# A change to a kernel

A Trainium2 kernel in raw Bass. Each change is traced through the code before it is run; then its result is given, and at the end why.

## The inputs

From the reference program:

~~~python
kernel_name = 'mk_seq_postln_d1_jaxref_r4_318cc2'
_drawn_inputs = setup_inputs
def setup_inputs(seed: int=0):
    np.random.seed(seed)
    _w = jnp.asarray
    def _L0_attn_setup():
        import jax, jax.numpy as jnp
        import numpy as np
        key = jax.random.key(seed)
        ks = jax.random.split(key, 5)
        B, S, D = (1, 1024, 512)
        H, Dh = (16, 128)
        scale = 1.0 / np.sqrt(D).astype(np.float32)
        return {'x': jax.random.normal(ks[0], (B, S, D), dtype=jnp.float32), 'W_K': jax.random.normal(ks[1], (H, Dh, D), dtype=jnp.float32) * scale, 'W_Q': jax.random.normal(ks[2], (H, Dh, D), dtype=jnp.float32) * scale, 'W_V': jax.random.normal(ks[3], (H, Dh, D), dtype=jnp.float32) * scale, 'W_O': jax.random.normal(ks[4], (D, H * Dh), dtype=jnp.float32) * scale}
    _L0_attn_in = _L0_attn_setup()
    def _L0_ffn_setup():
        import jax, jax.numpy as jnp
        import numpy as np
        B, T = (1, 128)
        DIM = 512
        MOE_INTER = 352
        N_EXPERTS = 64
        TOPK = 6
        N_SHARED = 2
        SHARED_INTER = N_SHARED * MOE_INTER
        CAPACITY = 128
        ROUTE_SCALE = 1.0
        key = jax.random.key(seed)
        ks = jax.random.split(key, 8)
        def w(k, shape, fan_in):
            return jax.random.normal(k, shape, jnp.float32) * fan_in ** (-0.5)
        return {'x': jax.random.normal(ks[0], (B, T, DIM), jnp.float32), 'gate_w': w(ks[1], (N_EXPERTS, DIM), DIM), 'w1': w(ks[2], (N_EXPERTS, MOE_INTER, DIM), DIM), 'w2': w(ks[3], (N_EXPERTS, DIM, MOE_INTER), MOE_INTER), 'w3': w(ks[4], (N_EXPERTS, MOE_INTER, DIM), DIM), 'sw1': w(ks[5], (SHARED_INTER, DIM), DIM), 'sw2': w(ks[6], (DIM, SHARED_INTER), SHARED_INTER), 'sw3': w(ks[7], (SHARED_INTER, DIM), DIM)}
    _L0_ffn_in = _L0_ffn_setup()
    _d = {'L0_attn_x': _L0_attn_in['x'], 'L0_attn_W_K': _L0_attn_in['W_K'], 'L0_attn_W_Q': _L0_attn_in['W_Q'], 'L0_attn_W_V': _L0_attn_in['W_V'], 'L0_attn_W_O': _L0_attn_in['W_O'], 'L0_ffn_gate_w': _L0_ffn_in['gate_w'], 'L0_ffn_w1': _L0_ffn_in['w1'], 'L0_ffn_w2': _L0_ffn_in['w2'], 'L0_ffn_w3': _L0_ffn_in['w3'], 'L0_ffn_sw1': _L0_ffn_in['sw1'], 'L0_ffn_sw2': _L0_ffn_in['sw2'], 'L0_ffn_sw3': _L0_ffn_in['sw3']}
    _x0 = _d['L0_attn_x']
    _d['L0_attn_x'] = jax.random.normal(jax.random.fold_in(jax.random.key(seed), 1), (1, 2048, 512), dtype=_x0.dtype)
    del _x0
    return _d
def setup_inputs(seed=0):
    import zlib
    import numpy as np
    out = dict(_drawn_inputs(seed))
    spreads = {}
    factors = {}
    for name, (base, spread) in spreads.items():
        noise = np.random.default_rng([zlib.crc32(name.encode()), seed]).standard_normal(out[name].shape)
        drawn = base * np.exp(spread * noise) if base else spread * noise
        out[name] = jnp.asarray(drawn.astype(out[name].dtype))
    for name, factor in factors.items():
        out[name] = (out[name] * factor).astype(out[name].dtype)
    return out
~~~

## The kernel

This version passes the check below. Parts that the changes do not touch are left out, as marked.

~~~python
from contextlib import ExitStack
import numpy as np
import concourse.bass as bass
from concourse import mybir
P = 128
F32 = mybir.dt.float32
F32R = mybir.dt.float32r
BF16 = mybir.dt.bfloat16
I32 = mybir.dt.int32
U32 = mybir.dt.uint32
ALU = mybir.AluOpType
ACT = mybir.ActivationFunctionType
AX_X = mybir.AxisListType.X
SEQ, DM, HEADS, DH = 2048, 512, 16, 128
EXPERTS, INTER, TOPK, CAPACITY = 64, 352, 6, 128
SHARED_PARTS = 2
EPS = 1e-5
MASKED = -1.0e10
LOG_LEAST = -87.3365
DT = DM // P
CHUNK = 512
CHUNKS = SEQ // CHUNK
RPC = CHUNK // P
TILES = SEQ // P
PAIRS = HEADS // 2
SCALE = float(1.0 / np.sqrt(np.float32(DH)))
INTER_TILES = [(0, 128), (128, 128), (256, 96)]
SLOTS = EXPERTS * CAPACITY
PASSES = ((0, 0), (0, 1), (1, 0))
def after(i, per, k):
    return i * per + (per + k)
def wait_apart(eng, waited, sem, value):
    eng.wait_ge(sem, value)
    eng.sem_inc(waited, 1)
def split_x(nc, xT, x_parts):
    with ExitStack() as ctx:
        raw = ctx.enter_context(nc.sbuf_tensor("x_raw", [P, CHUNKS, DT * CHUNK], F32))
        hi = ctx.enter_context(nc.sbuf_tensor("x_split_hi", [P, CHUNKS, DT * CHUNK], F32R))
        lo = ctx.enter_context(nc.sbuf_tensor("x_split_lo", [P, CHUNKS, DT * CHUNK], F32R))
        loaded = [ctx.enter_context(nc.semaphore(f"x_loaded{c}")) for c in range(CHUNKS)]
        hi_made = ctx.enter_context(nc.semaphore("x_hi_made"))
        lo_made = ctx.enter_context(nc.semaphore("x_lo_made"))
        stored = ctx.enter_context(nc.semaphore("x_parts_stored"))
        block = ctx.enter_context(nc.Block())
        @block.sync
        def _(sp):
            for c in range(CHUNKS):
                sp.dma_start(raw[:, c], xT[c]).then_inc(loaded[c], 16)
            for c in range(CHUNKS):
                sp.wait_ge(hi_made, c + 1)
                sp.dma_start(x_parts[c, 0], hi[:, c].bitcast(F32)).then_inc(stored, 16)
                sp.wait_ge(lo_made, c + 1)
                sp.dma_start(x_parts[c, 1], lo[:, c].bitcast(F32)).then_inc(stored, 16)
            sp.wait_ge(stored, 16 * 2 * CHUNKS)
        @block.scalar
        def _(act):
            for c in range(CHUNKS):
                act.wait_ge(loaded[c], 16)
                nc.scalar.activation(hi[:, c], raw[:, c], ACT.Copy).then_inc(hi_made, 1)
        @block.vector
        def _(dve):
            for c in range(CHUNKS):
                dve.wait_ge(loaded[c], 16)
                dve.wait_ge(hi_made, c + 1)
                nc.vector.tensor_tensor(lo[:, c], raw[:, c], hi[:, c].bitcast(F32),
                                        ALU.subtract).then_inc(lo_made, 1)
def attention_plan():
    units = [(h, c) for c in range(CHUNKS) for h in range(2)]
    plan = []
    AHEAD = 2
    def tiles_of(u):
        h, c = units[u]
        n = RPC * (c + 1)
        steps = [("turn", h, c, j) for j in range(min(AHEAD, n))]
        for j in range(n):
            if j + AHEAD < n:
                steps.append(("turn", h, c, j + AHEAD))
            steps.append(("pv", h, c, j))
        return steps
    for u in range(len(units) + 1):
        if u < len(units):
            h, c = units[u]
            if h == 0:
                plan.append(("proj", c))
        behind = tiles_of(u - 1) if u else []
        rows = [("row", *units[u], r) for r in range(RPC)] if u < len(units) else []
        per = -(-len(behind) // RPC)
        for r in range(RPC):
            if rows:
                plan.append(rows[r])
            if u and r == RPC - 1:
                plan.append(("norm", *units[u - 1]))
            plan += behind[r * per:(r + 1) * per]
            if u and r == 0:
                plan.append(("inverse", *units[u - 1]))
        if u:
            plan.append(("out", *units[u - 1]))
    return plan
def attention(nc, x_parts, w_qkv, z_dram, gathered_x):
    plan = attention_plan()
    BANKS = 4
    TURNS = 3
    jobs = []
    for step in plan:
        if step[0] == "proj":
            c = step[1]
            jobs += [("q", c, 0), ("k", c, 0), ("q", c, 1), ("k", c, 1), ("v", c, 0), ("v", c, 1)]
        if step[0] == "row":
            _, h, c, r = step
            jobs += [("s", h, c, r, kc) for kc in range(c + 1)]
        if step[0] == "norm":
            jobs.append(step)
    assert len(jobs) % BANKS == 0
    job_at = {job: n for n, job in enumerate(jobs)}
    turn_at = {s: n for n, s in enumerate(s for s in plan if s[0] == "turn")}
    pv_at = {("turn", *s[1:]): n for n, s in enumerate(s for s in plan if s[0] == "pv")}
    unit_at = {s[1:]: n for n, s in enumerate(s for s in plan if s[0] == "norm")}
    units = list(unit_at)
    turns = list(turn_at)
    n_jobs, n_turns, n_units = len(jobs), len(turns), len(unit_at)
    scores_jobs = [j for j in jobs if j[0] == "s"]
    proj_jobs = [j for j in jobs if j[0] in "qkv"]
    exp_at = {j: n for n, j in enumerate(scores_jobs)}
    proj_at = {j: n for n, j in enumerate(proj_jobs)}
    rows = [s[1:] for s in plan if s[0] == "row"]
    row_at = {s: n for n, s in enumerate(rows)}
    n_exp, n_proj, n_rows = len(scores_jobs), len(proj_jobs), len(rows)
    w_load_steps = [("proj", 1), ("proj", 2), ("row", 0, CHUNKS - 1, 2), ("row", 0, CHUNKS - 1, 3)]
    w_split_steps = [("row", 0, CHUNKS - 1, 1), ("row", 0, CHUNKS - 1, 2),
                     ("row", 1, CHUNKS - 1, 1), ("row", 1, CHUNKS - 1, 2)]
    def widths(c, r, kc):
        used = CHUNK if kc < c else (r + 1) * P
        return used, max(used, 2 * P)
    with ExitStack() as ctx:
        def sb(name, shape, dt):
            return ctx.enter_context(nc.sbuf_tensor(name, shape, dt))
        def ps(name, shape, dt=F32):
            return ctx.enter_context(nc.psum_tensor(name, shape, dt))
        def sem(name):
            return ctx.enter_context(nc.semaphore(name))
        x_sb = sb("x_sb", [P, 2, DT, CHUNK], F32R)
        w_raw = sb("w_raw", [P, 2, 6 * DH], F32)
        w_sb = [sb(f"w_{n}", [P, DT, 6 * DH], F32R) for n in ("hi", "lo")]
# ... lines 144 to 162 left out
        bank = ps("bank", [P, BANKS, CHUNK])
# ... lines 164 to 169 left out
        x_in = sem("x_in")
        w_in = [sem(f"w_in{n}") for n in range(2)]
        w_hi_made = sem("w_hi_made")
        w_split = sem("w_split")
        job_ready = sem("job_ready")
        proj_hi = sem("proj_hi")
        proj_lo = sem("proj_lo")
# ... lines 177 to 179 left out
        exp_done = sem("exp_done")
# ... lines 181 to 186 left out
        spread_done = sem("spread_done")
# ... lines 188 to 191 left out
        def ring_back(n):
            if n >= TURNS:
                return TURNS
            last = max(m for m in range(n_turns) if m % TURNS == n)
            return n + n_turns - last
        def proj_dst(part, job):
            kind, c, m = job
            if kind == "q":
                return q_sb[part][:, m, :]
            if kind == "k":
                return k_sb[part][:, m, c * CHUNK:(c + 1) * CHUNK]
            t = c * RPC + 2 * m
            return v_sb[part][:, t:t + 2, :].rearrange("p t n -> p (t n)")
        @block.gpsimd
        def _(pool):
            nc.gpsimd.memset(zeros[:], 0.0).then_inc(pool_const, 1)
            nc.gpsimd.memset(ident[:], 0.0).then_inc(const_step, 1)
            nc.gpsimd.memset(causal_bf[:], 0.0).then_inc(const_step, 1)
            pool.wait_ge(const_step, 2)
            nc.gpsimd.affine_select(out=ident[:], in_=ident[:], compare_op=ALU.not_equal, fill=1.0,
                                    base=0, pattern=[[-1, P]], channel_multiplier=1).then_inc(pool_const, 1)
            nc.gpsimd.affine_select(out=causal_bf[:], in_=causal_bf[:], compare_op=ALU.is_ge, fill=MASKED,
                                    base=0, pattern=[[-1, P]], channel_multiplier=1).then_inc(pool_const, 1)
        @block.sync
        def _(sp):
            sp.wait_ge(pool_const, 3)
            zero_src = zeros[:, :].rearrange("p (a n) -> p a n", a=1).to_broadcast([P, DM // P, P])
            for dt in range(2):
                sp.dma_start(w_raw[:, dt], w_qkv[0, dt]).then_inc(w_in[dt % 2], 16)
            for dt in range(2, DT):
                sp.wait_ge(w_split, dt - 1)
                sp.dma_start(w_raw[:, dt % 2], w_qkv[0, dt]).then_inc(w_in[dt % 2], 16)
            def load_x(c):
                sp.dma_start(x_sb[:, 0].bitcast(F32), x_parts[c, 0].rearrange("p (t n) -> p t n", t=DT)).then_inc(x_in, 16)
                sp.dma_start(x_sb[:, 1].bitcast(F32), x_parts[c, 1].rearrange("p (t n) -> p t n", t=DT)).then_inc(x_in, 16)
            load_x(0)
            with sp.Fori(0, PAIRS) as i:
                for step in plan:
                    if step[0] == "proj":
                        c = step[1]
                        sp.wait_ge(job_ready, after(i, n_jobs, job_at["v", c, 1] + 1))
                        if c < CHUNKS - 1:
                            load_x(c + 1)
                        for n in range(EXPERTS // PAIRS // CHUNKS):
                            e = i * (EXPERTS // PAIRS) + (c * (EXPERTS // PAIRS // CHUNKS) + n)
                            sp.dma_start(gathered_x[bass.ds(e, 1)].rearrange("a p (t n) -> (a p) t n", n=P),
                                         zero_src).then_inc(zero_out, 16)
                    if step == ("row", 1, CHUNKS - 1, 0):
                        load_x(0)
                    if step in w_load_steps:
                        dt = w_load_steps.index(step)
                        sp.wait_ge(w_split, i * DT + (DT + dt - 1))
                        sp.dma_start(w_raw[:, dt % 2], w_qkv[bass.ds((i + 1) % PAIRS, 1), dt]
                                     .rearrange("a p n -> (a p) n")).then_inc(w_in[dt % 2], 16)
            sp.wait_ge(x_in, 32 * (CHUNKS * PAIRS + 1))
            sp.wait_ge(zero_out, 16 * EXPERTS)
        @block.scalar
        def _(act):
            act.wait_ge(pool_const, 3)
            nc.scalar.activation(ident_bf[:], ident[:], ACT.Copy).then_inc(act_const, 1)
            def split_w(base, pieces=range(DT)):
                for dt in pieces:
                    act.wait_ge(w_in[dt % 2], base * (16 // 2) + (16 * (dt // 2) + 16))
                    nc.scalar.activation(w_sb[0][:, dt], w_raw[:, dt % 2], ACT.Copy).then_inc(w_hi_made, 1)
            split_w(0)
            act.sem_inc(exp_done, n_exp)
            act.sem_inc(spread_done, n_units)
            for n in range(2):
                act.sem_inc(z_out[n], 8 * n_units)
            with act.Fori(0, PAIRS) as i:
                def project(c):
                    for job in [j for j in proj_jobs if j[1] == c]:
                        act.wait_ge(job_ready, after(i, n_jobs, job_at[job] + 1))
                        src = bank[:, job_at[job] % BANKS]
                        nc.scalar.activation(proj_dst(0, job), src, ACT.Copy).then_inc(proj_hi, 1)
                def exp(h, c, r, kc):
                    row, u = row_at[h, c, r], unit_at[h, c]
                    if kc == 0:
                        act.wait_ge(bias_done, i * n_rows + (row + 1))
                        act.wait_ge(diag_done, after(i, n_units, u - 1))
                    used, _ = widths(c, r, kc)
                    nc.scalar.activation(probs[:, u % 2, r, kc * CHUNK:kc * CHUNK + used],
                                         bank[:, job_at["s", h, c, r, kc] % BANKS, 0:used], ACT.Exp,
                                         bias=neg_max[:, row % 2:row % 2 + 1], scale=SCALE,
                                         accum_out=sums[:, u % 2, r, kc:kc + 1]).then_inc(exp_done, 1)
                def turn(s):
                    n = turn_at[s]
                    lo_col = max(0, s[3] - RPC * s[2]) * P
                    act.wait_ge(turn_ready, i * n_turns + (n + 1))
                    act.wait_ge(pv_done, after(i, n_turns, n - ring_back(n) + 1))
                    nc.scalar.activation(pT_sb[0][:, n % TURNS, lo_col:], turned[:, n % TURNS, lo_col:],
                                         ACT.Copy).then_inc(turn_hi, 1)
                def store_z(u):
                    h, c = units[u]
                    dst = z_dram[c * RPC:(c + 1) * RPC, :, bass.ds(i * 2 + h, 1), :].rearrange("t p a n -> p (t a) n")
                    act.dma_start(dst, z_sb[:, u % 2].rearrange("p (t n) -> p t n", n=P)).then_inc(z_out[u % 2], 16)
                late = []
                for step in plan:
                    if step[0] != "turn" and step[0] != "pv":
                        for bank_of_row in late:
                            exp(*bank_of_row)
                        late = []
                    if step[0] == "proj":
                        project(step[1])
                    if step[0] == "row":
                        late = [(*step[1:], kc) for kc in range(step[2] + 1)]
                    if step[0] == "turn":
# ... lines 299 to 313 left out
            for n in range(2):
                act.wait_ge(z_out[n], 8 * n_units * (PAIRS + 1))
        @block.vector
        def _(dve):
            nc.vector.memset(spread_sb[:], 1.0).then_inc(dve_const, 1)
            dve.wait_ge(dve_const, 1)
            nc.vector.tensor_copy(ones[:], spread_sb[:, 0:P]).then_inc(dve_const, 1)
            dve.sem_inc(proj_lo, n_proj)
            dve.sem_inc(turn_lo, n_turns)
            dve.sem_inc(diag_done, n_units)
            dve.sem_inc(z_done, n_units)
            def split_w(base, pieces=range(DT)):
                for dt in pieces:
                    dve.wait_ge(w_hi_made, base + (dt + 1))
                    nc.vector.tensor_tensor(w_sb[1][:, dt], w_raw[:, dt % 2], w_sb[0][:, dt].bitcast(F32),
                                            ALU.subtract).then_inc(w_split, 1)
            split_w(0)
            dve.wait_ge(pool_const, 3)
            with dve.Fori(0, PAIRS) as i:
                def project(c):
                    for job in [j for j in proj_jobs if j[1] == c]:
                        dve.wait_ge(proj_hi, i * n_proj + (proj_at[job] + 1))
                        nc.vector.tensor_tensor(proj_dst(1, job), bank[:, job_at[job] % BANKS],
                                                proj_dst(0, job).bitcast(F32), ALU.subtract).then_inc(proj_lo, 1)
                def maxima(h, c, r):
                    row = row_at[h, c, r]
                    first = exp_at["s", h, c, r, 0]
                    if row >= 2:
                        h2, c2, r2 = rows[row - 2]
                        dve.wait_ge(exp_done, after(i, n_exp, exp_at["s", h2, c2, r2, c2] + 1))
                    else:
                        dve.wait_ge(exp_done, after(i, n_exp, 0))
                    for kc in range(c + 1):
                        job = ("s", h, c, r, kc)
                        used, _ = widths(c, r, kc)
                        dve.wait_ge(job_ready, after(i, n_jobs, job_at[job] + 1))
                        dst = max_part[:, row % 2, kc:kc + 1]
                        nc.vector.reduce_max(dst, bank[:, job_at[job] % BANKS, 0:used],
                                             axis=AX_X).then_inc(part_done, 1)
                    dve.wait_ge(part_done, i * n_exp + (first + c + 1))
                    nc.vector.reduce_max(row_max[:, row % 2:row % 2 + 1], max_part[:, row % 2, 0:c + 1],
                                         axis=AX_X).then_inc(max_done, 1)
                    dve.wait_ge(max_done, i * n_rows + (row + 1))
                    nc.vector.tensor_scalar(neg_max[:, row % 2:row % 2 + 1], row_max[:, row % 2:row % 2 + 1],
                                            -SCALE, None, ALU.mult).then_inc(bias_done, 1)
                def inverse(h, c):
# ... lines 360 to 369 left out
                    mark.then_inc(sum_step, 1)
                    dve.wait_ge(sum_step, i * (3 * n_units) + (3 * u + 3))
                    for r in range(RPC):
                        mark = nc.vector.scalar_tensor_tensor(diag[1][:, r], ident[:], inv[:, u % 2, r:r + 1],
                                                              diag[0][:, r].bitcast(F32), ALU.mult, ALU.subtract)
                    mark.then_inc(diag_done, 1)
                for step in plan:
                    if step[0] == "proj":
                        project(step[1])
                    if step[0] == "row":
                        maxima(*step[1:])
                    if step[0] == "turn":
# ... lines 382 to 389 left out
                    if step[0] == "out":
# ... lines 391 to 393 left out
                        dve.wait_ge(spread_done, after(i, n_units, u + 1))
                        dve.wait_ge(z_out[u % 2], i * (8 * n_units) + (8 * n_units + 16 * (u // 2)))
                        nc.vector.tensor_tensor(z_sb[:, u % 2], z_ps[:], spread_sb[:], ALU.mult).then_inc(z_done, 1)
                    if step in w_split_steps:
                        split_w(i * DT + DT, [w_split_steps.index(step)])
        @block.tensor
        def _(pe):
            pe.sem_inc(job_ready, n_jobs)
            pe.sem_inc(pv_done, n_turns)
            pe.wait_ge(pool_const, 3)
            pe.wait_ge(act_const, 1)
            pe.wait_ge(dve_const, 2)
            pe.wait_ge(w_split, DT)
            with pe.Fori(0, PAIRS) as i:
                def take(n):
                    m = n - BANKS
                    old = jobs[m]
                    back = 0 if m >= 0 else 1
                    if old[0] == "s":
                        pe.wait_ge(exp_done, after(i, n_exp, exp_at[old] + 1 - back * n_exp))
                    elif old[0] == "norm":
                        pe.wait_ge(spread_done, after(i, n_units, unit_at[old[1:]] + 1 - back * n_units))
                    else:
                        pe.wait_ge(proj_lo, after(i, n_proj, proj_at[old] + 1 - back * n_proj))
                    return bank[:, n % BANKS]
                def project(c):
                    pe.wait_ge(x_in, i * (32 * CHUNKS) + (32 * c + 32))
                    if c == 0:
                        pe.wait_ge(w_split, i * DT + DT)
                    for h in range(2):
                        for kind in range(2):
                            job = ("qk"[kind], c, h)
                            dst = take(job_at[job])
                            cols = slice((2 * h + kind) * DH, (2 * h + kind + 1) * DH)
                            for dt in range(DT):
                                for a, b in PASSES:
                                    mark = nc.tensor.matmul(dst, w_sb[a][:, dt, cols], x_sb[:, b, dt, :],
                                                            start=(dt == 0 and (a, b) == PASSES[0]),
                                                            stop=(dt == DT - 1 and (a, b) == PASSES[-1]))
                            mark.then_inc(job_ready, 1)
                    for half in range(2):
                        dst = take(job_at["v", c, half])
                        for t in range(2):
                            rows_ = slice((2 * half + t) * P, (2 * half + t + 1) * P)
                            for dt in range(DT):
                                for a, b in PASSES:
                                    mark = nc.tensor.matmul(dst[:, t * 2 * DH:(t + 1) * 2 * DH],
                                                            x_sb[:, a, dt, rows_], w_sb[b][:, dt, 4 * DH:],
                                                            start=(dt == 0 and (a, b) == PASSES[0]),
                                                            stop=(dt == DT - 1 and (a, b) == PASSES[-1]))
                        mark.then_inc(job_ready, 1)
                def scores(h, c, r):
                    if r == 0:
                        pe.wait_ge(proj_lo, after(i, n_proj, proj_at["k", c, h] + 1))
                    for kc in range(c + 1):
                        n = job_at["s", h, c, r, kc]
                        dst = take(n)
                        used, width = widths(c, r, kc)
                        for a, b in PASSES:
                            mark = nc.tensor.matmul(dst[:, 0:width], q_sb[a][:, h, r * P:(r + 1) * P],
                                                    k_sb[b][:, h, kc * CHUNK:kc * CHUNK + width],
                                                    start=(a, b) == PASSES[0], stop=(a, b) == PASSES[-1])
                            if kc == c and (a, b) == PASSES[0]:
                                nc.tensor.matmul(dst[:, r * P:(r + 1) * P], ident_bf[:], causal_bf[:],
                                                 start=False, stop=False, skip_group_check=True)
                        mark.then_inc(job_ready, 1)
# ... lines 460 to 470 left out
                def value(s):
                    _, h, c, j = s
                    n = turn_at["turn", h, c, j]
                    first = max(0, j - RPC * c)
                    if j == 0:
                        pe.wait_ge(z_done, after(i, n_units, unit_at[h, c]))
                        pe.wait_ge(proj_lo, after(i, n_proj, proj_at["v", c, 1] + 1))
                    pe.wait_ge(turn_lo, after(i, n_turns, n + 1))
                    for a, b in PASSES:
                        mark = nc.tensor.matmul(z_ps[:, first * P:], v_sb[a][:, j, h * DH:(h + 1) * DH],
                                                pT_sb[b][:, n % TURNS, first * P:],
                                                start=(j == 0 and (a, b) == PASSES[0]),
                                                stop=(j == RPC * (c + 1) - 1 and (a, b) == PASSES[-1]),
                                                skip_group_check=True)
                    mark.then_inc(pv_done, 1)
                for step in plan:
                    if step[0] == "proj":
                        project(step[1])
                    if step[0] == "row":
                        scores(*step[1:])
                    if step[0] == "turn":
                        turn(step)
                    if step[0] == "pv":
                        value(step)
                    if step[0] == "norm":
                        dst = take(job_at[step])
                        pe.wait_ge(diag_done, after(i, n_units, unit_at[step[1:]] + 1))
                        for part in range(2):
                            mark = nc.tensor.matmul(dst, ones[:], diag[part][:].rearrange("p r n -> p (r n)"),
                                                    start=part == 0, stop=part == 1)
                        mark.then_inc(job_ready, 1)
def project_and_route(nc, z_dram, w_o, gate_w, x_rows, x1_dram, x1T_parts, gathered_x, routes):
    slot_of, gate_of = routes
    BIG = 1 << 20
    with ExitStack() as ctx:
        def sb(name, shape, dt=F32):
            return ctx.enter_context(nc.sbuf_tensor(name, shape, dt))
        def ps(name, shape, dt=F32):
            return ctx.enter_context(nc.psum_tensor(name, shape, dt))
        def sem(name):
            return ctx.enter_context(nc.semaphore(name))
        NB = 2
# ... lines 513 to 565 left out
        x_in = [sem(f"xr_in{n}") for n in range(NB)]
# ... lines 567 to 589 left out
        STEPS = 27
        @block.gpsimd
        def _(pool):
            nc.gpsimd.memset(ident[:], 0.0).then_inc(pool_step, 1)
            nc.gpsimd.memset(before_bf[:], 1.0).then_inc(pool_step, 1)
            nc.gpsimd.iota(iota_i[:], pattern=[[1, EXPERTS]], base=0, channel_multiplier=0).then_inc(pool_const, 1)
            pool.wait_ge(pool_step, 2)
            nc.gpsimd.affine_select(out=ident[:], in_=ident[:], compare_op=ALU.not_equal, fill=1.0,
                                    base=0, pattern=[[-1, P]], channel_multiplier=1).then_inc(pool_const, 1)
            nc.gpsimd.affine_select(out=before_bf[:], in_=before_bf[:], compare_op=ALU.is_gt, fill=0.0,
                                    base=0, pattern=[[1, P]], channel_multiplier=-1).then_inc(pool_const, 1)
            flat = gathered_x.rearrange("e c d -> (e c) d")
            last_slot = nc.gpsimd.to_reg(SLOTS - 1)
            pool.sem_inc(rows_left, NB)
            with pool.Fori(0, TILES // NB) as i:
                for b in range(NB):
                    wait_apart(pool, waited, placed, after(i, NB, b + 1))
                    for k in range(TOPK):
                        nc.gpsimd.indirect_dma_start(
                            flat, bass.IndirectOffsetOnAxis(ap=slot[:, b, k:k + 1], axis=0), x1[:, b], None,
                            bounds_check=last_slot, oob_is_err=False).then_inc(moved, 16)
                    pool.wait_ge(moved, (i * NB + (b + 1)) * (16 * TOPK))
                    pool.sem_inc(rows_left, 1)
# ... lines 613 to 650 left out
        def _(act):
            for h in range(HEADS):
                act.wait_ge(wo_in[h % 2], 16 * (h // 2) + 16)
                nc.scalar.activation(wo[0][:, h], wo_raw[:, h % 2], ACT.Copy).then_inc(wo_hi, 1)
            def split(i, b):
                act.wait_ge(z_in[b], i * 16 + 16)
                act.wait_ge(out_ready, after(i, NB, b - 1))
                nc.scalar.activation(z[0][:, b], z_raw[:, b], ACT.Copy).then_inc(z_hi, 1)
            def tiles(i, last):
                for b in range(NB):
                    if b + 1 < NB:
                        split(i, b + 1)
                    elif not last:
                        split(i + 1, 0)
                    act.wait_ge(chain, i * (NB * STEPS) + (b * STEPS + 3))
                    nc.scalar.activation(small[:, 0:1], mv[:, 1:2], ACT.Sqrt, bias=eps[:]).then_inc(rooted, 1)
                    act.wait_ge(t_ready, i * NB + (b + 1))
                    act.wait_ge(l_ready, after(i, NB, b - 1))
                    nc.scalar.activation(x1T[:, b].rearrange("p t n -> p (t n)"), t_ps[:], ACT.Copy
                                         ).then_inc(t_read, 1)
                    act.wait_ge(t_stored[b], after(i, 32, 0))
                    nc.scalar.activation(xT_part[0][:, b].rearrange("p t n -> p (t n)"), t_ps[:], ACT.Copy
                                         ).then_inc(t_hi, 1)
                    act.wait_ge(l_read, after(i, NB, b + 1))
                    nc.scalar.activation(ex[:], lg_c[:], ACT.Exp, accum_out=small[:, 4:5]).then_inc(exp_ready, 1)
            act.wait_ge(credits, 1)
            split(0, 0)
            with act.Fori(0, TILES // NB - 1) as i:
                tiles(i, False)
            tiles(TILES // NB - 1, True)
# ... lines 681 to 689 left out
            def project(i, b):
                pe.wait_ge(z_lo, after(i, NB, b + 1))
                pe.wait_ge(out_read, after(i, NB, b - 1))
                for h in range(HEADS):
                    for m, n in PASSES:
                        mark = nc.tensor.matmul(o_ps[:, b], z[m][:, b, h], wo[n][:, h],
                                                start=h == 0 and (m, n) == PASSES[0],
                                                stop=h == HEADS - 1 and (m, n) == PASSES[-1])
                mark.then_inc(out_ready, 1)
# ... lines 699 to 744 left out
            def split(i, b):
                dve.wait_ge(z_hi, i * NB + (b + 1))
                nc.vector.tensor_tensor(z[1][:, b], z_raw[:, b], z[0][:, b].bitcast(F32),
                                        ALU.subtract).then_inc(z_lo, 1)
# ... lines 749 to 809 left out
            def tiles(i, last):
                done[:] = [0, i]
                for b in range(NB):
                    tile(i, b, last)
# ... lines 814 to 824 left out
def experts(nc, gathered_x, x1T_parts, w13, w2, s13, s2, y_dram, shared_dram):
    with ExitStack() as ctx:
        def sb(name, shape, dt=F32):
            return ctx.enter_context(nc.sbuf_tensor(name, shape, dt))
        def ps(name, shape, dt=F32):
            return ctx.enter_context(nc.psum_tensor(name, shape, dt))
        def sem(name):
            return ctx.enter_context(nc.semaphore(name))
        BODIES = 8
        NE = EXPERTS // BODIES
        NS = TILES * SHARED_PARTS // BODIES
        UNITS = [("s", u // 3) if u % 3 == 2 else ("e", 2 * (u // 3) + u % 3) for u in range(NE + NS)]
        NU = len(UNITS)
        unit_of = {unit: u for u, unit in enumerate(UNITS)}
        PIECES = [(2 * INTER, P)] * DT + [(DM, rows) for _, rows in INTER_TILES]
        NP = len(PIECES)
        IT = len(INTER_TILES)
# ... lines 842 to 867 left out
        NT = len(tjobs)
# ... lines 869 to 891 left out
        def job_before(n):
            return n == 0
        def dst_of(part, n, p, up, down):
            cols, rows = PIECES[p]
            return up[part][:, n, p, :] if p < DT else down[part][0:rows, n, p - DT, :]
        @block.gpsimd
        def _(pool):
            nc.gpsimd.memset(ident[:], 0.0).then_inc(pool_step, 1)
            pool.wait_ge(pool_step, 1)
            nc.gpsimd.affine_select(out=ident[:], in_=ident[:], compare_op=ALU.not_equal, fill=1.0,
                                    base=0, pattern=[[-1, P]], channel_multiplier=1).then_inc(pool_const, 1)
# ... lines 903 to 1147 left out
def combine(nc, y_dram, shared_dram, x1_dram, out_rows, routes):
    slot_of, gate_of = routes
    with ExitStack() as ctx:
        def sb(name, shape, dt=F32):
            return ctx.enter_context(nc.sbuf_tensor(name, shape, dt))
        def sem(name):
            return ctx.enter_context(nc.semaphore(name))
        NB = 2
        STEPS = TOPK + 10
        rows = sb("rows", [P, NB, TOPK, DM])
# ... lines 1158 to 1179 left out
        def _(pool):
            flat = y_dram.rearrange("e c d -> (e c) d")
            last_slot = nc.gpsimd.to_reg(SLOTS - 1)
            pool.wait_ge(cleared, 1)
            with pool.Fori(0, TILES // NB) as i:
                for b in range(NB):
                    pool.wait_ge(summed, after(i, NB, b - 1))
                    wait_apart(pool, waited, slots_ready, i * NB + (b + 1))
                    for k in range(TOPK):
                        nc.gpsimd.indirect_dma_start(
                            rows[:, b, k], None, flat, bass.IndirectOffsetOnAxis(ap=slot[:, b, k:k + 1], axis=0),
                            bounds_check=last_slot, oob_is_err=False).then_inc(gathered[b], 16)
        @block.sync
        def _(sp):
            with sp.Fori(0, TILES // NB) as i:
                for b in range(NB):
                    t = i * NB + b
                    sp.wait_ge(summed, after(i, NB, b - 1))
                    sp.dma_start(shared[:, b], shared_dram[bass.ds(t * P, P)]).then_inc(loaded[b], 16)
                    sp.dma_start(x1[:, b], x1_dram[bass.ds(t * P, P)]).then_inc(loaded[b], 16)
        @block.scalar
        def _(act):
            for b in range(NB):
                act.sem_inc(stored[b], 16)
            with act.Fori(0, TILES // NB) as i:
                for b in range(NB):
                    t = i * NB + b
                    act.wait_ge(chain, i * (NB * STEPS) + (b * STEPS + TOPK + 4))
                    nc.scalar.activation(small[:, 0:1], mv[:, 1:2], ACT.Sqrt, bias=eps[:]).then_inc(rooted, 1)
                    act.wait_ge(y_ready, i * NB + (b + 1))
                    act.dma_start(out_rows[bass.ds(t * P, P)], y[:, b]).then_inc(stored[b], 16)
            for b in range(NB):
                act.wait_ge(stored[b], 16 * TILES // NB + 16)
# ... lines 1213 to 1226 left out
            def places(i, b):
                nc.vector.tensor_copy(gate[:, b], gate_of[:, bass.ds(i * NB + b, 1)].rearrange("p a k -> p (a k)"))
                nc.vector.tensor_copy(slot[:, b], slot_of[:, bass.ds(i * NB + b, 1)].rearrange("p a k -> p (a k)")
                                      ).then_inc(slots_ready, 1)
# ... lines 1231 to 1262 left out
def post_ln_layer(nc, xT, x_rows, w_qkv, w_o, gate_w, w13, w2, s13, s2, out):
    def dram(name, shape):
        return nc.dram_tensor(name, shape, F32, kind="Internal").ap()
# ... lines 1266 to 1272 left out
    with (
        nc.sbuf_tensor("slot_of", [P, TILES, TOPK], U32) as slot_of,
        nc.sbuf_tensor("gate_of", [P, TILES, TOPK], F32) as gate_of,
# ... lines 1276 to 1288 left out
        qk = np.stack([a["L0_attn_W_Q"], a["L0_attn_W_K"]], 1).reshape(PAIRS, 4 * DH, DM)
# ... lines 1290 to 1305 left out
def kernel(**inputs):
# ... lines 1307 to 1312 left out
    for name in ("xT", "x_rows", "w_qkv", "w_o", "gate_w", "w13", "w2", "s13", "s2"):
        a = _np.ascontiguousarray(lay_out(name, inputs, _np))
        arrays[f"in_{name}"] = a
        args.append(nc.dram_tensor(f"in_{name}", a.shape, _mybir.dt.from_np(a.dtype), kind="ExternalInput").ap())
    out = nc.dram_tensor("out", (SEQ, DM), F32, kind="ExternalOutput").ap()
# ... lines 1318 to 1321 left out
~~~

## The check

Each version is built for the chip and then run in the instruction-level simulator with its race detector on. The run must end, and the outputs must be finite and agree with the reference within bounds. A version can fail by a data race, a semaphore race, a deadlock, NaN or inf, wrong values, a read of memory that it has not written, or a refusal by the build. The simulator fills memory that was never written with NaN and refuses most reads of bytes that still belong to an earlier tile.

## Change 1, to the kernel above

~~~diff
--- before.py
+++ after.py
@@ -77,45 +77,54 @@
                 steps.append(("turn", h, c, j + AHEAD))
             steps.append(("pv", h, c, j))
         return steps
+    def between(u, r):
+        if u == len(units):
+            return [], [[], [("q", 0, 0)], [("k", 0, 0)], [("q", 0, 1), ("k", 0, 1)]][r]
+        h, c = units[u]
+        if h == 1:
+            if c + 1 == CHUNKS:
+                return [], []
+            return [[], [], [], [("q", c + 1, 0)]][r], [[], [], [("k", c + 1, 0)], []][r]
+        if c == 0:
+            return [], [[("v", 0, 0)], [("v", 0, 1)], [], []][r]
+        return [], [[("k", c, 1)], [("q", c, 1)], [("v", c, 0)], [("v", c, 1)]][r]
     for u in range(len(units) + 1):
-        if u < len(units):
-            h, c = units[u]
-            if h == 0:
-                plan.append(("proj", c))
         behind = tiles_of(u - 1) if u else []
-        rows = [("row", *units[u], r) for r in range(RPC)] if u < len(units) else []
         per = -(-len(behind) // RPC)
+        norm_at = RPC - 1 if u < len(units) else 1
         for r in range(RPC):
-            if rows:
-                plan.append(rows[r])
-            if u and r == RPC - 1:
+            first, last = between(u, r)
+            if u < len(units):
+                plan.append(("row", *units[u], r))
+            if u and r == norm_at:
                 plan.append(("norm", *units[u - 1]))
+            plan += [("job", *job) for job in first]
             plan += behind[r * per:(r + 1) * per]
             if u and r == 0:
                 plan.append(("inverse", *units[u - 1]))
+            plan += [("job", *job) for job in last]
         if u:
             plan.append(("out", *units[u - 1]))
-    return plan
+    return plan, units
 def attention(nc, x_parts, w_qkv, z_dram, gathered_x):
-    plan = attention_plan()
+    plan, units = attention_plan()
     BANKS = 4
     TURNS = 3
     jobs = []
     for step in plan:
-        if step[0] == "proj":
-            c = step[1]
-            jobs += [("q", c, 0), ("k", c, 0), ("q", c, 1), ("k", c, 1), ("v", c, 0), ("v", c, 1)]
+        if step[0] == "job":
+            jobs.append(step[1:])
         if step[0] == "row":
             _, h, c, r = step
             jobs += [("s", h, c, r, kc) for kc in range(c + 1)]
         if step[0] == "norm":
             jobs.append(step)
-    assert len(jobs) % BANKS == 0
+    early = [("q", 0, 0), ("k", 0, 0), ("q", 0, 1), ("k", 0, 1)]
+    assert len(jobs) % BANKS == 0 and jobs[-len(early):] == early
     job_at = {job: n for n, job in enumerate(jobs)}
     turn_at = {s: n for n, s in enumerate(s for s in plan if s[0] == "turn")}
     pv_at = {("turn", *s[1:]): n for n, s in enumerate(s for s in plan if s[0] == "pv")}
-    unit_at = {s[1:]: n for n, s in enumerate(s for s in plan if s[0] == "norm")}
-    units = list(unit_at)
+    unit_at = {unit: n for n, unit in enumerate(units)}
     turns = list(turn_at)
     n_jobs, n_turns, n_units = len(jobs), len(turns), len(unit_at)
     scores_jobs = [j for j in jobs if j[0] == "s"]
@@ -125,9 +134,8 @@
     rows = [s[1:] for s in plan if s[0] == "row"]
     row_at = {s: n for n, s in enumerate(rows)}
     n_exp, n_proj, n_rows = len(scores_jobs), len(proj_jobs), len(rows)
-    w_load_steps = [("proj", 1), ("proj", 2), ("row", 0, CHUNKS - 1, 2), ("row", 0, CHUNKS - 1, 3)]
-    w_split_steps = [("row", 0, CHUNKS - 1, 1), ("row", 0, CHUNKS - 1, 2),
-                     ("row", 1, CHUNKS - 1, 1), ("row", 1, CHUNKS - 1, 2)]
+    w_load_steps = [("row", 0, 1, 0), ("row", 0, 2, 0), ("row", 1, CHUNKS - 1, 1), ("row", 1, CHUNKS - 1, 2)]
+    w_split_steps = [("row", 1, CHUNKS - 1, r) for r in range(RPC)]
     def widths(c, r, kc):
         used = CHUNK if kc < c else (r + 1) * P
         return used, max(used, 2 * P)
@@ -227,17 +235,14 @@
             load_x(0)
             with sp.Fori(0, PAIRS) as i:
                 for step in plan:
-                    if step[0] == "proj":
-                        c = step[1]
+                    if step[0:2] == ("job", "v") and step[3] == 1:
+                        c = step[2]
                         sp.wait_ge(job_ready, after(i, n_jobs, job_at["v", c, 1] + 1))
-                        if c < CHUNKS - 1:
-                            load_x(c + 1)
+                        load_x((c + 1) % CHUNKS)
                         for n in range(EXPERTS // PAIRS // CHUNKS):
                             e = i * (EXPERTS // PAIRS) + (c * (EXPERTS // PAIRS // CHUNKS) + n)
                             sp.dma_start(gathered_x[bass.ds(e, 1)].rearrange("a p (t n) -> (a p) t n", n=P),
                                          zero_src).then_inc(zero_out, 16)
-                    if step == ("row", 1, CHUNKS - 1, 0):
-                        load_x(0)
                     if step in w_load_steps:
                         dt = w_load_steps.index(step)
                         sp.wait_ge(w_split, i * DT + (DT + dt - 1))
@@ -255,15 +260,16 @@
                     nc.scalar.activation(w_sb[0][:, dt], w_raw[:, dt % 2], ACT.Copy).then_inc(w_hi_made, 1)
             split_w(0)
             act.sem_inc(exp_done, n_exp)
+            act.sem_inc(proj_hi, n_proj - len(early))
             act.sem_inc(spread_done, n_units)
             for n in range(2):
                 act.sem_inc(z_out[n], 8 * n_units)
+            def project(i, job):
+                act.wait_ge(job_ready, after(i, n_jobs, job_at[job] + 1))
+                nc.scalar.activation(proj_dst(0, job), bank[:, job_at[job] % BANKS], ACT.Copy).then_inc(proj_hi, 1)
+            for job in early:
+                project(-1, job)
             with act.Fori(0, PAIRS) as i:
-                def project(c):
-                    for job in [j for j in proj_jobs if j[1] == c]:
-                        act.wait_ge(job_ready, after(i, n_jobs, job_at[job] + 1))
-                        src = bank[:, job_at[job] % BANKS]
-                        nc.scalar.activation(proj_dst(0, job), src, ACT.Copy).then_inc(proj_hi, 1)
                 def exp(h, c, r, kc):
                     row, u = row_at[h, c, r], unit_at[h, c]
                     if kc == 0:
@@ -287,12 +293,13 @@
                     act.dma_start(dst, z_sb[:, u % 2].rearrange("p (t n) -> p t n", n=P)).then_inc(z_out[u % 2], 16)
                 late = []
                 for step in plan:
-                    if step[0] != "turn" and step[0] != "pv":
+                    straight_after_row = step[0] == "job" and step[1] == "q" and step[2] > 0 and step[3] == 0
+                    if step[0] not in ("turn", "pv", "norm") and not straight_after_row:
                         for bank_of_row in late:
                             exp(*bank_of_row)
                         late = []
-                    if step[0] == "proj":
-                        project(step[1])
+                    if step[0] == "job":
+                        project(i, step[1:])
                     if step[0] == "row":
                         late = [(*step[1:], kc) for kc in range(step[2] + 1)]
                     if step[0] == "turn":
@@ -318,7 +325,7 @@
             nc.vector.memset(spread_sb[:], 1.0).then_inc(dve_const, 1)
             dve.wait_ge(dve_const, 1)
             nc.vector.tensor_copy(ones[:], spread_sb[:, 0:P]).then_inc(dve_const, 1)
-            dve.sem_inc(proj_lo, n_proj)
+            dve.sem_inc(proj_lo, n_proj - len(early))
             dve.sem_inc(turn_lo, n_turns)
             dve.sem_inc(diag_done, n_units)
             dve.sem_inc(z_done, n_units)
@@ -329,12 +336,13 @@
                                             ALU.subtract).then_inc(w_split, 1)
             split_w(0)
             dve.wait_ge(pool_const, 3)
+            def project(i, job):
+                dve.wait_ge(proj_hi, after(i, n_proj, proj_at[job] + 1))
+                nc.vector.tensor_tensor(proj_dst(1, job), bank[:, job_at[job] % BANKS],
+                                        proj_dst(0, job).bitcast(F32), ALU.subtract).then_inc(proj_lo, 1)
+            for job in early:
+                project(-1, job)
             with dve.Fori(0, PAIRS) as i:
-                def project(c):
-                    for job in [j for j in proj_jobs if j[1] == c]:
-                        dve.wait_ge(proj_hi, i * n_proj + (proj_at[job] + 1))
-                        nc.vector.tensor_tensor(proj_dst(1, job), bank[:, job_at[job] % BANKS],
-                                                proj_dst(0, job).bitcast(F32), ALU.subtract).then_inc(proj_lo, 1)
                 def maxima(h, c, r):
                     row = row_at[h, c, r]
                     first = exp_at["s", h, c, r, 0]
@@ -374,8 +382,8 @@
                                                               diag[0][:, r].bitcast(F32), ALU.mult, ALU.subtract)
                     mark.then_inc(diag_done, 1)
                 for step in plan:
-                    if step[0] == "proj":
-                        project(step[1])
+                    if step[0] == "job":
+                        project(i, step[1:])
                     if step[0] == "row":
                         maxima(*step[1:])
                     if step[0] == "turn":
@@ -398,56 +406,57 @@
                         split_w(i * DT + DT, [w_split_steps.index(step)])
         @block.tensor
         def _(pe):
-            pe.sem_inc(job_ready, n_jobs)
+            pe.sem_inc(job_ready, n_jobs - len(early))
             pe.sem_inc(pv_done, n_turns)
             pe.wait_ge(pool_const, 3)
             pe.wait_ge(act_const, 1)
             pe.wait_ge(dve_const, 2)
-            pe.wait_ge(w_split, DT)
+            def take(i, n):
+                m = n - BANKS
+                old = jobs[m]
+                back = 0 if m >= 0 else 1
+                if old[0] == "s":
+                    pe.wait_ge(exp_done, after(i, n_exp, exp_at[old] + 1 - back * n_exp))
+                elif old[0] == "norm":
+                    pe.wait_ge(spread_done, after(i, n_units, unit_at[old[1:]] + 1 - back * n_units))
+                else:
+                    pe.wait_ge(proj_lo, after(i, n_proj, proj_at[old] + 1 - back * n_proj))
+                return bank[:, n % BANKS]
+            def project(i, job):
+                kind, c, m = job
+                if job in early:
+                    pe.wait_ge(x_in, i * (32 * CHUNKS) + 32 * (CHUNKS + 1))
+                    pe.wait_ge(w_split, i * DT + 2 * DT)
+                else:
+                    pe.wait_ge(x_in, i * (32 * CHUNKS) + 32 * (c + 1))
+                dst = take(i, job_at[job])
+                if kind == "v":
+                    for t in range(2):
+                        rows_ = slice((2 * m + t) * P, (2 * m + t + 1) * P)
+                        for dt in range(DT):
+                            for a, b in PASSES:
+                                mark = nc.tensor.matmul(dst[:, t * 2 * DH:(t + 1) * 2 * DH],
+                                                        x_sb[:, a, dt, rows_], w_sb[b][:, dt, 4 * DH:],
+                                                        start=(dt == 0 and (a, b) == PASSES[0]),
+                                                        stop=(dt == DT - 1 and (a, b) == PASSES[-1]))
+                else:
+                    first = (2 * m + "qk".index(kind)) * DH
+                    for dt in range(DT):
+                        for a, b in PASSES:
+                            mark = nc.tensor.matmul(dst, w_sb[a][:, dt, first:first + DH], x_sb[:, b, dt, :],
+                                                    start=(dt == 0 and (a, b) == PASSES[0]),
+                                                    stop=(dt == DT - 1 and (a, b) == PASSES[-1]))
+                mark.then_inc(job_ready, 1)
+            for job in early:
+                project(-1, job)
             with pe.Fori(0, PAIRS) as i:
-                def take(n):
-                    m = n - BANKS
-                    old = jobs[m]
-                    back = 0 if m >= 0 else 1
-                    if old[0] == "s":
-                        pe.wait_ge(exp_done, after(i, n_exp, exp_at[old] + 1 - back * n_exp))
-                    elif old[0] == "norm":
-                        pe.wait_ge(spread_done, after(i, n_units, unit_at[old[1:]] + 1 - back * n_units))
-                    else:
-                        pe.wait_ge(proj_lo, after(i, n_proj, proj_at[old] + 1 - back * n_proj))
-                    return bank[:, n % BANKS]
-                def project(c):
-                    pe.wait_ge(x_in, i * (32 * CHUNKS) + (32 * c + 32))
-                    if c == 0:
-                        pe.wait_ge(w_split, i * DT + DT)
-                    for h in range(2):
-                        for kind in range(2):
-                            job = ("qk"[kind], c, h)
-                            dst = take(job_at[job])
-                            cols = slice((2 * h + kind) * DH, (2 * h + kind + 1) * DH)
-                            for dt in range(DT):
-                                for a, b in PASSES:
-                                    mark = nc.tensor.matmul(dst, w_sb[a][:, dt, cols], x_sb[:, b, dt, :],
-                                                            start=(dt == 0 and (a, b) == PASSES[0]),
-                                                            stop=(dt == DT - 1 and (a, b) == PASSES[-1]))
-                            mark.then_inc(job_ready, 1)
-                    for half in range(2):
-                        dst = take(job_at["v", c, half])
-                        for t in range(2):
-                            rows_ = slice((2 * half + t) * P, (2 * half + t + 1) * P)
-                            for dt in range(DT):
-                                for a, b in PASSES:
-                                    mark = nc.tensor.matmul(dst[:, t * 2 * DH:(t + 1) * 2 * DH],
-                                                            x_sb[:, a, dt, rows_], w_sb[b][:, dt, 4 * DH:],
-                                                            start=(dt == 0 and (a, b) == PASSES[0]),
-                                                            stop=(dt == DT - 1 and (a, b) == PASSES[-1]))
-                        mark.then_inc(job_ready, 1)
                 def scores(h, c, r):
                     if r == 0:
-                        pe.wait_ge(proj_lo, after(i, n_proj, proj_at["k", c, h] + 1))
+                        later = max(proj_at["q", c, h], proj_at["k", c, h])
+                        pe.wait_ge(proj_lo, after(i, n_proj, later + 1 - (0 if c else n_proj)))
                     for kc in range(c + 1):
                         n = job_at["s", h, c, r, kc]
-                        dst = take(n)
+                        dst = take(i, n)
                         used, width = widths(c, r, kc)
                         for a, b in PASSES:
                             mark = nc.tensor.matmul(dst[:, 0:width], q_sb[a][:, h, r * P:(r + 1) * P],
@@ -474,6 +483,7 @@
                     first = max(0, j - RPC * c)
                     if j == 0:
                         pe.wait_ge(z_done, after(i, n_units, unit_at[h, c]))
+                    if j == RPC * c:
                         pe.wait_ge(proj_lo, after(i, n_proj, proj_at["v", c, 1] + 1))
                     pe.wait_ge(turn_lo, after(i, n_turns, n + 1))
                     for a, b in PASSES:
@@ -484,8 +494,8 @@
                                                 skip_group_check=True)
                     mark.then_inc(pv_done, 1)
                 for step in plan:
-                    if step[0] == "proj":
-                        project(step[1])
+                    if step[0] == "job":
+                        project(i, step[1:])
                     if step[0] == "row":
                         scores(*step[1:])
                     if step[0] == "turn":
@@ -493,7 +503,7 @@
                     if step[0] == "pv":
                         value(step)
                     if step[0] == "norm":
-                        dst = take(job_at[step])
+                        dst = take(i, job_at[step])
                         pe.wait_ge(diag_done, after(i, n_units, unit_at[step[1:]] + 1))
                         for part in range(2):
                             mark = nc.tensor.matmul(dst, ones[:], diag[part][:].rearrange("p r n -> p (r n)"),
~~~

### Trace

1. Diff, in order.
 - `attention_plan`: `between(u, r)` places single jobs; `("proj", c)` goes; `norm_at` becomes 3, or 1 in the tail.
 - `attention`: `jobs`, `early` and `unit_at` are rebuilt; `w_load_steps` and `w_split_steps` move (`w_raw`, `w_sb`).
 - SP: `load_x((c + 1) % CHUNKS)` follows v job 1 (`x_sb`, `x_in`).
 - ACT: `proj_hi` is seeded, early jobs are peeled off, and the flush rule for `late` changes.
 - DVE: the `proj_lo` seed shrinks, `project` takes one job, and early jobs are peeled off.
 - PE: the `job_ready` seed shrinks; `take(i, n)` and `project(i, job)` are hoisted; waits change in `scores` and `value`.

2. Plan by hand. The units are (0,0),(1,0),(0,1),(1,1),(0,2),(1,2),(0,3),(1,3). Unit (0,0) gives s(0,0,0,0), v(0,0), s(0,0,1,0), v(0,1), and so on. Units (1,c) with c<3 put k(c+1,0) after row 2's tiles and q(c+1,0) directly after row 3 and the norm. Units (0,c) with c>0 place k1, q1, v0 and v1 after the tiles of rows 0 to 3. The tail gives norm(1,3), q00, k00, q01, k01. The count is 24 + 80 + 8 = 112, which is 0 mod 4, and the last four are `early`, so the assertion holds.

3. Do the peeled jobs count correctly? `after(-1, per, k)` is k. `job_ready` starts at 108, and q00 at index 108 is awaited as 109, its own increment. `proj_hi` and `proj_lo` start at 20, and the first early wait is 21. In the loop at i=0, `after(0, 24, proj_at + 1)` is 25 for the first projection, and the semaphore holds 24 beforehand. `take(-1, 108..111)` looks at s(1,3,3,2), s(1,3,3,3), norm(0,3) and norm(1,3). These are met by `act.sem_inc(exp_done, n_exp)` and `act.sem_inc(spread_done, n_units)`, both ahead of ACT's early jobs. The prologue gets through.

4. Is `x_sb` overwritten too early? Each chunk's q and k jobs precede its v job 1, and SP waits for `job_at["v", c, 1] + 1`. TensorE matmuls complete in program order, so that increment covers them. The early `x_in` wait is 128i + 160: 32 initially plus four loads of 32 per trip, and 32 at i=-1. Chunk c waits for 128i + 32(c+1). Each value has one meaning, because the next load is issued only after the consuming jobs.

5. Weights. Splits sit at rows (1,3,0..3), after v(3,1) in unit (0,3). ACT waited for that job's `job_ready` in `project`, and DVE for its `proj_hi`, so old readers of `w_sb` are finished. Loads 0 and 1 wait for `w_split` 4i+3 and 4i+4. Loads 2 and 3 wait for 4i+5 and 4i+6, which come from splits 0 and 1. The early wait `i * DT + 2 * DT` is 4 at i=-1 and 4i+8 in the loop. ACT's call of `split_w` in the loop is in left-out lines.

6. Are q, k or v overwritten while read? q(c+1,0) arrives in unit (1,c), whose scores use head 1; head 0's readers are older PE work. The early k01 follows every score of (1,3). `scores` waits on the later of q and k, minus `n_proj` for chunk 0, which matches the early values. `value` asks for v(c,1) at `j == RPC * c`, the first tile that reads chunk c. These accesses are ordered.

7. Bank reuse against the new ACT order. ACT sets `late` at a row. It now skips the flush for "turn", "pv", "norm" and any step where `step[1] == "q" and step[2] > 0 and step[3] == 0`. It then runs `project(i, step[1:])`, which first waits for that q job's `job_ready`. Can PE produce q(c+1,0) while the exps of row (1,c,3) are still pending? The job at n-4 decides.
 - c=0: the order is s(1,0,2,0), k(1,0), s(1,0,3,0), norm(0,0), q(1,0). The predecessor is s(1,0,2,0), whose exp was flushed at the latest at job k(1,0), which does not match the exception. No cycle through this.
 - c=1: k(2,0), s(1,1,3,0), s(1,1,3,1), norm(0,1), q(2,0). The predecessor is k(2,0), which needs only `proj_lo` from work already done. No cycle.
 - c=2: s(1,2,3,0), s(1,2,3,1), s(1,2,3,2), norm(0,2), q(3,0). The predecessor is s(1,2,3,0), a bank of the row that has just been deferred.

8. Follow c=2 at i=0. PE reaches job q(3,0), and `take` issues `pe.wait_ge(exp_done, after(i, n_exp, exp_at[old] + 1 ...))` with old = s(1,2,3,0). Its exp_at is the count before it: chunk 0 gives 8, chunk 1 gives 16, (0,2) gives 12 and rows 0 to 2 of (1,2) give 9, so 45. With n_exp = 80 the wait is for 80 + 46 = 126. ACT has flushed the exps up to row (1,2,2) at k(3,0), so `exp_done` stands at 125.

9. ACT then sees row (1,2,3) and sets `late`, sees the norm without flushing, and sees ("job","q",3,0), where `straight_after_row` is true. It calls `project`, waiting for `job_ready` of q(3,0). That increment hangs on the matmuls behind PE's wait for 126. The 126th increment comes from exp(1,2,3,0), later in ACT's stream. The cycle depends on no timing. Could an intervening step drain `late`? Between row 3 and the q job the plan holds only the norm, because `behind` is added after `first`. ACT's action at a norm is in the left-out lines; `late` was always empty there before, since the old rule flushed on it. The printed lines show no drain.

10. Norm alone at c=3: s(h,3,3,0..3) then norm, whose predecessor is s(h,3,3,0). PE would need an exp that ACT defers past the norm. If ACT waits for the norm job at that step, this is a second cycle; those lines are left out. For (0,3) the following tiles precede the next flush, but this point is met later than step 8 in any case.

11. Weighing. Counts, x loads, weight splits and operand reuse close. The deferred exps do not: with four banks, three score jobs plus a norm put q(3,0) on the bank of s(1,2,3,0), and ACT waits for q(3,0) before freeing it. This is certain in the first loop trip, ahead of any output. The forecast is a deadlock between TensorE and ScalarE.

Verdict before the run: it deadlocks (chance of passing: 4 in 100).

### Result

The version deadlocked.

~~~text
DeadlockException: Deadlock detected!
simulate(): machine quiescent with 35 timeline(s) still parked — deadlock:
  core 0 I-2080: parked on SemWait { wait: SyncWait { sync_type: semaphore, id: 117, ant_name: Some("proj_hi"), wait_mode: sem_ge_reg, wait_value: None, wait_reg: Some("DVE_tmp_2077") }, receive_overhead_ns: 7 }
  core 0 I-224: parked on SemWait { wait: SyncWait { sync_type: semaphore, id: 116, ant_name: Some("job_ready"), wait_mode: sem_ge_reg, wait_value: None, wait_reg: Some("SP_tmp_221") }, receive_overhead_ns: 0 }
  core 0 I-3647: parked on SemWait { wait: SyncWait { sync_type: semaphore, id: 122, ant_name: Some("exp_done"), wait_mode: sem_ge_reg, wait_value: None, wait_reg: Some("PE_tmp_3644") }, receive_overhead_ns: 29 }
~~~

## Trying a fix

Steps 7 to 9 found it: `exp_done` is PE's wait for s(1,2,3,0), and DVE's `proj_hi` and SP's `job_ready` fit work behind q(3,0); ACT's line is unprinted. Deferral must end before any job reusing a deferred bank, which also covers the norms in step 10.

~~~diff
--- before.py
+++ after.py
@@ -295,5 +295,7 @@
                 for step in plan:
                     straight_after_row = step[0] == "job" and step[1] == "q" and step[2] > 0 and step[3] == 0
-                    if step[0] not in ("turn", "pv", "norm") and not straight_after_row:
+                    job = step if step[0] == "norm" else step[1:]
+                    needs_late = job in job_at and jobs[job_at[job] - BANKS][1:] in late
+                    if needs_late or (step[0] not in ("turn", "pv", "norm") and not straight_after_row):
                         for bank_of_row in late:
                             exp(*bank_of_row)
~~~

The lookup flushes the row before q(3,0), norm(1,2) and norm(0,3), whose banks the deferred exps hold. q(1,0), q(2,0) and the other norms keep the new order. No job, semaphore count or memory size changes. The left-out ACT lines may drain `late` themselves, which membership in `late` tolerates. The remaining risk is a race or wrong value that the deadlock hid in the rearranged weight, x or norm traffic; the printed waits close. Chance of passing: 85 in 100.

The patched version passed the check.

The run confirms that the patched version ends with right values in the simulator; it was not run on a chip. The patch cures the deadlock but adds more order than needed: before q(3,0), norm(1,2) and norm(0,3) it issues the whole row, where the first exp alone frees the needed bank. That gives up the deferral at those three places. No run tested the norm branch alone.

## Why change 1 failed

The rule comes from the code: with `BANKS = 4`, an engine may wait for a job, or for anything that TensorE issues behind it, only after it has issued its own part in releasing the job four places earlier. The old flush on every step but `"turn"` and `"pv"` guaranteed that. A chip would hang too, since the cycle is in the program's own waits; the Trainium skill's "Debugging Trainium Hangs" lists an unsatisfiable set of semaphore waits as a usual cause.

The trace in hindsight. The forecast was right. Steps 7 to 9 decided it, and 112 jobs, index 45, wait 126 and count 125 all recount correctly. Step 5 left ScalarE's in-loop `split_w` unseen, and step 9 rested on left-out lines for ScalarE's action at a norm; the result agrees with no drain there. Step 10's second cycle, at norm(1,2) behind s(0,3,3,0), was not reached by the failing run, and whether it closes depends on left-out lines. The patched version does not have it, because `needs_late` also covers `"norm"`. The passing run also bears out, in the simulator, the counts and operand reuse closed in steps 3 to 6.

To carry over. When one engine's work on a ring of banks is deferred past another job, find the job `BANKS` places earlier for every step crossed, and check that the deferring engine issues its own part in that release before it waits on the newer job or on work queued behind it. Do it for each chunk size, since here chunks 0 and 1 were safe and chunk 2 was not.
